# A change to a kernel

A Trainium2 kernel in raw Bass. Each change is traced through the code before it is run; then its result is given, and at the end why.

## The inputs

From the reference program:

~~~python
kernel_name = 'mk_seq_preln_d1_jaxref_r8_572a75'
~~~

The reference program's inputs, by name, type and shape:

~~~text
L0_attn_x: float32 [8, 1024, 128]
L0_attn_Wq: float32 [1024, 128]
L0_attn_Wk: float32 [1024, 128]
L0_attn_Wv: float32 [1024, 128]
L0_attn_Wg: float32 [8, 128]
L0_attn_bg: float32 [8]
L0_attn_Wdl: float32 [96, 128]
L0_attn_Lparam: float32 [8, 12]
L0_attn_Wo: float32 [128, 1024]
L0_attn_ln_g: float32 [128]
L0_attn_ln_b: float32 [128]
L0_ffn_Wg: float32 [128, 8]
L0_ffn_bg: float32 [8]
L0_ffn_We: float32 [8, 128, 128]
L0_ffn_be: float32 [8, 128]
~~~

## The kernel

This version passes the check below. Parts that the changes do not touch are left out, as marked.

~~~python
from contextlib import ExitStack
import numpy as np
import concourse.bass as bass
from concourse import mybir
P = 128
B, T, D = 8, 1024, 128
H = 8
LV = 12
E = 8
NC = T // P
NH = B * H
NLV = 11
# ... lines 13 to 20 left out
NLOG = LV * H + H
# ... lines 22 to 33 left out
NT = sum(NC - j for j in range(NC))
BIAS_AT = [sum(NC - k for k in range(d)) for d in range(NC)]
GROUPS = []
for _lo in (0, T // 2):
    for _j in range(NC):
        _a = max(_j * P, _lo)
        if _a < _lo + T // 2:
            GROUPS.append((_j, _a, _lo + T // 2))
NG = len(GROUPS)
FIRST_OF = [[_a // (T // 2) for _j, _a, _b in GROUPS].index(f) for f in range(2)]
UNITS = [[(0, 0, 8)], [(1, 1, 7)], [(2, 2, 6)], [(4, 4, 4), (5, 5, 3)], [(3, 3, 5)]]
NU = len(UNITS)
CONST = {}
_at = 0
for _name, _n in (("ma0", NTA * P), ("ma1", NTA * P), ("mb1", NTB * P), ("mb2", NTB * P), ("mb4", NTB * P),
                  ("m9", P), ("m10", P), ("ident", P), ("tri", P), ("suf", P), ("first", E), ("off", TA)):
# ... lines 50 to 54 left out
def constants():
# ... lines 56 to 60 left out
    def put(name, a):
        lo, hi = CONST[name]
        a = a.reshape(a.shape[0], -1)
        out[:a.shape[0], lo:hi] = a
# ... lines 65 to 85 left out
    out[:, CONST["first"][0]:CONST["first"][1]] = E - np.arange(E)
    return out
def program(nc, x, Wq, Wk, Wv, Wg, bg, Wdl, Lparam, Wo, ln_g, ln_b, fWg, fbg, fWe, fbe, masks, table, out):
    m_dram = nc.dram_tensor("m_scratch", [H, P, 2, P], F32, kind="Internal").ap()
    n_dram = nc.dram_tensor("n_scratch", [H // 2, P, 2, 2, P], F32, kind="Internal").ap()
    ea_dram = nc.dram_tensor("ea_scratch", [B, H * LOW, 2, T], F16, kind="Internal").ap()
    eb_dram = nc.dram_tensor("eb_scratch", [B, H * HIGH, 2, T], F16, kind="Internal").ap()
    with ExitStack() as outer:
        def sb(name, shape, dt=F32):
            return outer.enter_context(nc.sbuf_tensor(name, shape, dt))
        cst = sb("cst", [P, NCST - NMASK])
        mask = sb("mask", [P, NMASK], F16)
        rows = sb("rows", [P, NLOG + 2 * P + E])
# ... lines 99 to 113 stand in the diff
Q_U, NV = 2, 4
FULL = [g for g, (_j, _a, _b) in enumerate(GROUPS) if _b - _a == P]
SPLIT = [g for g in range(NG) if g not in FULL]
FULL_KEYS = [GROUPS[g][0] for g in FULL]
SLOTS = H * NG
HALF = T // 2
HC = NC // 2
NA_ROWS = LOW * H
NE_ROWS = NLV * H
HALF_B = TB // 2
LAST_XB = (5, 13)
NGATE = 18
CHAIN_TILE = 6
# ... lines 127 to 132 left out
PE_MORE = {9: [('Y', 0)], 24: [('Y', 1)], 66: [('T', 0)], 80: [('Z', 0), ('T', 1)], 124: [('X', 0)], 128: [('Z', 1)],
# ... lines 134 to 137 left out
DVE_MORE = {16: [('t_stat', 2), ('t_stat', 1), ('t_stat', 0)], 20: [('t_stat', 3)], 21: [('o', 1)],
# ... lines 139 to 142 left out
            192: [('softplus', 1), ('guard', 0)], 200: [('sums', 0)], 204: [('log', 0)], 208: [('up', 1)],
# ... lines 144 to 147 left out
ACT_MORE = {2: [('y', 0)], 33: [('y', 1)], 41: [('t_apply', 0)], 44: [('t_apply', 1), ('t_apply', 3)],
            54: [('t_apply', 2)], 66: [('t_high', 0)], 88: [('t_high', 1)], 116: [('apply2', 0)],
            124: [('x_high', 0), ('apply2', 3)], 134: [('x_high', 1)], 144: [('abs', 0)], 145: [('num', 0)],
            149: [('exp', 0)], 158: [('ln', 0)], 190: [('lnl', 0)], 214: [('l_high', 0)], 240: [('l_high', 1)]}
# ... lines 152 to 155 left out
TOKEN_PIECES = ("T", "Z", "G", "EL")
AUX_KINDS = ("q", "v", "Y", "T", "Z", "X", "L", "G", "EL", "H")
LAST_TAKER = {"Y": (ACT_MORE, "y"), "T": (DVE_MORE, "t_low"), "Z": (DVE_MORE, "z"), "G": (DVE_MORE, "sums"),
# ... lines 159 to 175 left out
FIRST_PIECES = [("C", 0, 0), ("R", 0, 0), ("T", 0, 0), ("T", 0, 1), ("Z", 0, 0), ("Z", 0, 1), ("G", 0, 0),
                ("EL", 0, 0), ("EL", 0, 1), ("q", 0, 0), ("q", 0, 1), ("v", 0, 0), ("v", 0, 1), ("v", 0, 2), ("v", 0, 3),
                ("q", 1, 0), ("q", 1, 1)]
LAST_PIECES = [("Y", B - 1, 0), ("Y", B - 1, 1), ("X", B - 1, 0), ("X", B - 1, 1), ("L", B - 1, 0)]
LAST_SIDE = ((3,), (2, 3))
LAST_CHAIN = 5
AUX_AT = {}
_count, _until = [0, 0], [-1000, -999]
_order = [(p, -99 + _i) for _i, p in enumerate(FIRST_PIECES)]
_order += [p for _n in range(NH) for _g in range(4 * NG) for p in slot_pieces(_n, _g)]
_order += [(p, 4 * NH * NG + _i) for _i, p in enumerate(LAST_PIECES)]
for _p, _at in _order:
    _k = 0 if _until[0] < _until[1] else 1
    AUX_AT[_p] = (len(AUX_AT), _k, _count[_k])
    _count[_k] += 1
# ... lines 191 to 197 stand in the diff
        def pb(name, shape):
            return ctx.enter_context(nc.psum_tensor(name, shape, F32))
        def sem(name):
            return ctx.enter_context(nc.semaphore(name))
        xt_hi = [sb(f"xt_hi{k}", [P, T], F32R) for k in range(2)]
        xt_lo = [sb(f"xt_lo{k}", [P, T], F32R) for k in range(2)]
        mt = [sb(f"mt{k}", [P, 2, P], F32R) for k in range(2)]
        nt = sb("nt", [P, 2, 2, P], F32R)
        ra = [sb(f"ra{k}", [P, NTA, TA, NC], F16) for k in range(2)]
        rb = [sb(f"rb{k}", [KB, NTB, TB, NC], F16) for k in range(2)]
        q_hi = [sb(f"q_hi{k}", [P, T], F32R) for k in range(2)]
        q_lo = [sb(f"q_lo{k}", [P, T], F32R) for k in range(2)]
        q_full = [sb(f"q_full{k}", [P, 2 * P]) for k in range(2)]
        x_full = [sb(f"x_full{k}", [P, 2 * P]) for k in range(2)]
        v_all = sb("v_all", [P, 2, 3, NC, P], F32R)
        v_hi, v_lo = v_all[:, 0], v_all[:, 1]
        v_full = sb("v_full", [P, 3, len(FULL), P])
        w_all = sb("w_all", [P, 2 * NT * P])
        w = [w_all[:, k * NT * P:(k + 1) * NT * P].rearrange("p (i n) -> p i n", n=P) for k in range(2)]
        a_all = sb("a_all", [P, NA * 512])
        a = [a_all[:, k * 512:(k + 1) * 512] for k in range(NA)]
        a_hi = [sb(f"a_hi{k}", [P, 512], F32R) for k in range(NA)]
        a_lo = [sb(f"a_lo{k}", [P, 512], F32R) for k in range(NA)]
        bias = [sb(f"bias{k}", [P, H, NT]) for k in range(2)]
        onesq = sb("onesq", [P, P])
        mhalf, mhalf_exp = sb("mhalf", [P, NC]), sb("mhalf_exp", [P, NC])
# ... lines 224 to 229 stand in the diff
        t_rs, e_rs1, e_rs2 = (sb(f"{k}_rs", [P, NC]) for k in ("t", "e1", "e2"))
        t_sh, e_sh1, e_sh2 = (sb(f"{k}_sh", [P, NC]) for k in ("t", "e1", "e2"))
        z = sb("z", [P, NC, NLOG])
        lz = sb("lz", [P, NC, NLOG])
        gd = sb("gd", [P, NC, H])
        sums = sb("sums", [P, 3, NC, H])
        run = sb("run", [P, NC, H])
        late = sb("late", [P, 2, T])
        x2t = sb("x2t", [P, 2, T], F32R)
        yx, yn = (late[:, k, :].rearrange("p (i c) -> p i c", c=P) for k in range(2))
        x2t_hi, x2t_lo = x2t[:, 0, :], x2t[:, 1, :]
        gl = [sb(f"gl{k}", [P, NC, E]) for k in range(8)]
        gm = [sb(f"gm{k}", [P, NC]) for k in range(6)]
        yt = late[:, 0, :]
        def first_use(at, n, rows_=P):
            return w_all[0:rows_, at:at + n]
        WD = H * P
# ... lines 247 to 253 stand in the diff
        be8 = first_use(W1 + 2 * WD + 4 * E, P, E)
        we_v = we.rearrange("p (e c) -> p e c", e=E)
        wcr = first_use(W1 + 4 * WD, P, NLOG)
        row1 = first_use(W1 + 4 * WD + P, NLOG + 2 * P + E, 1)
        m_two, n_two = (two[:, :, :].rearrange("p a n -> p (a n)").rearrange("p (h k n) -> p h k n", h=H, k=2)
                        for two in (late, x2t))
        o_ps = pb("o_ps", [P, T])
        s_ps = pb("s_ps", [P, 2, 512])
        l_ps = pb("l_ps", [P, 2, 512])
        aux = pb("aux", [P, 2, 512])
        pm = pn = o_ps
        l2_ps = o_ps[:, :].rearrange("p (f c) -> p f c", f=2)
        last_banks = [s_ps[:, 0, :], s_ps[:, 1, :], l_ps[:, 0, :], l_ps[:, 1, :], o_ps[:, 0:512], o_ps[:, 512:], aux[:, 0, :],
                      aux[:, 1, :]]
        NB = len(last_banks)
        side = [w_all[:, k * T:(k + 1) * T].rearrange("p (i c) -> p i c", c=P) for k in range(3)]
        pt = s_ps[:, :, :].rearrange("p a n -> p (a n)")
        mask_in, n_in = sem("mask_in"), sem("n_in")
        s_qk, s_vo, s_we, s_cst, s_ones = (sem(n) for n in ("s_qk", "s_vo", "s_we", "s_cst", "s_ones"))
        s_lw, s_row, s_exp = sem("s_lw"), sem("s_row"), sem("s_exp")
        s_m, s_wot, s_wotc, s_n, s_wet = (sem(n) for n in ("s_m", "s_wot", "s_wotc", "s_n", "s_wet"))
        s_hi, s_lo, s_mst, s_nst = (sem(n) for n in ("s_hi", "s_lo", "s_mst", "s_nst"))
        s_cat, s_rows, s_fwg, s_wes, s_wetc = (sem(n) for n in ("s_cat", "s_rows", "s_fwg", "s_wes", "s_wetc"))
        ra_in, rb_in, m_in = ([sem(f"{n}{k}") for k in range(2)] for n in ("ra_in", "rb_in", "m_in"))
        l_mm, w_done, zeroed = sem("l_mm"), sem("w_done"), sem("zeroed")
        s_mm, a_done, a_hi_done, a_lo_done = sem("s_mm"), sem("a_done"), sem("a_hi_done"), sem("a_lo_done")
        q_full_done, x_full_done = sem("q_full_done"), sem("x_full_done")
# ... lines 281 to 287 stand in the diff
        out_done = [sem(f"out_done{f}") for f in range(2)]
        RA_IN, RB_IN, EL = TA * 16, TB * 16, 4 * 16
        lng = rows[:, NLOG:NLOG + P]
        lnb = rows[:, NLOG + P:NLOG + 2 * P]
        fb = rows[:, NLOG + 2 * P:NLOG + 2 * P + E]
        halves = [slice(f * HC, (f + 1) * HC) for f in range(2)]
        def bank(piece):
            return aux[:, AUX_AT[piece][1], :]
        def freed(piece):
            return aux_free[AUX_AT[piece][1]]
        def wait_full(eng, piece):
            eng.wait_ge(aux_full, AUX_AT[piece][0] + 1)
        def wait_taken(eng, piece):
            eng.wait_ge(freed(piece), AUX_AT[piece][2] + 1)
# ... lines 302 to 314 left out
        def over_experts(col):
            return col[:, :, None].broadcast_to([P, NC, E])
        def permuted(src, r0, r1, q, f):
            return src[r0:r1, :].rearrange("r (q t i) -> r q t i", q=q, i=NC)[:, :, :, f * HC:(f + 1) * HC]
        def per_head(t_):
            return t_.rearrange("p (h c) -> p h c", h=H)
# ... lines 321 to 324 left out
        def load_ra(eng, n, qs):
            b, h = divmod(n, H)
            for q in qs:
                eng.dma_start(ra[n % 2][q * 2 * LOW:(q + 1) * 2 * LOW, :, q, :],
                              ea_dram[b, h * LOW:(h + 1) * LOW, :, q * T // TA:(q + 1) * T // TA]
                              .rearrange("l r (t i) -> (l r) t i", i=NC)).then_inc(ra_in[n % 2], 16)
        def load_rb(eng, n, qs):
            b, h = divmod(n, H)
            for q in qs:
                eng.dma_start(rb[n % 2][q * 2 * HIGH:(q + 1) * 2 * HIGH, :, q, :],
                              eb_dram[b, h * HIGH:(h + 1) * HIGH, :, q * T // TB:(q + 1) * T // TB]
# ... lines 336 to 339 left out
        def mean_var(dve, b, part, stats, mv, ve, s_st, s_mv, s_ve):
# ... lines 341 to 344 left out
            dve.tensor_tensor(mv[:, 1, tiles], even, odd, ALU.add).then_inc(s_mv, 1)
            dve.tensor_tensor(mv[:, 2, tiles], even, odd, ALU.subtract).then_inc(s_mv, 1)
            dve.tensor_tensor(mv[:, 3, tiles], stats[:, tiles, 2], stats[:, tiles, 5], ALU.add).then_inc(s_mv, 1)
            dve.wait_ge(s_mv, base + 3)
            dve.tensor_scalar(mv[:, 0, tiles], mv[:, 1, tiles], -0.5, None, ALU.mult).then_inc(s_mv, 1)
            dve.scalar_tensor_tensor(mv[:, 4, tiles], mv[:, 2, tiles], 0.25, mv[:, 2, tiles], ALU.mult,
                                     ALU.mult).then_inc(s_mv, 1)
            dve.tensor_scalar(mv[:, 5, tiles], mv[:, 3, tiles], 1.0 / D, EPS, ALU.mult, ALU.add).then_inc(s_mv, 1)
            dve.wait_ge(s_mv, base + MEAN_VAR)
            dve.tensor_tensor(ve[:, tiles], mv[:, 4, tiles], mv[:, 5, tiles], ALU.add).then_inc(s_ve, parts(part))
        def pool_mean_var(pool, b, stats, mv, ve, s_st, s_mv, s_ve):
            base = b * MEAN_VAR
            pool.wait_ge(s_st, NC * (b + 1))
            pool.tensor_tensor(mv[:, 1, :], stats[:, :, 1], stats[:, :, 4], ALU.add).then_inc(s_mv, 1)
            pool.tensor_tensor(mv[:, 3, :], stats[:, :, 2], stats[:, :, 5], ALU.add).then_inc(s_mv, 1)
            pool.wait_ge(s_mv, base + 2)
            pool.tensor_scalar(mv[:, 0, :], mv[:, 1, :], -0.5, None, ALU.mult).then_inc(s_mv, 1)
            pool.tensor_scalar(mv[:, 5, :], mv[:, 3, :], 1.0 / D, EPS, ALU.mult, ALU.add).then_inc(s_mv, 1)
            pool.wait_ge(s_mv, base + 4)
            pool.tensor_tensor(mv[:, 2, :], stats[:, :, 1], mv[:, 0, :], ALU.add).then_inc(s_mv, 1)
            pool.wait_ge(s_mv, base + 5)
            pool.tensor_tensor(mv[:, 4, :], mv[:, 2, :], mv[:, 2, :], ALU.mult).then_inc(s_mv, 1)
            pool.wait_ge(s_mv, base + MEAN_VAR)
            pool.tensor_tensor(ve[:, :], mv[:, 4, :], mv[:, 5, :], ALU.add).then_inc(s_ve, 2)
        def apply(eng, b, i0, dst, src, rs, sh, s_sh, s_dst):
            eng.wait_ge(s_sh, 2 * b + i0 // HC + 1)
            for i in range(i0, i0 + 2):
                eng.tensor_scalar(dst[:, i, :], src[:, i, :], rs[:, i:i + 1], sh[:, i:i + 1],
                                  ALU.mult, ALU.add).then_inc(s_dst, 1)
        def token_apply(eng, b, i0):
            apply(eng, b, i0, tx, tx, t_rs, t_sh, t["sh"], t[f"xn{i0 // HC}"])
        def second_apply(eng, b, i0):
            apply(eng, b, i0, yx, yn, e_rs2, e_sh2, e["sh2"], e[f"x2{i0 // HC}"])
        with nc.Block() as block:
            @block.sync
            def _(sp):
                def load_x(b):
                    if b:
                        sp.wait_ge(t["stored"], EL * b)
                    sp.dma_start(tx[:, :, :], x[b].rearrange("(i t) c -> t i c", i=NC)).then_inc(t["x_in"], 16)
# ... lines 385 to 396 left out
                def load_last_x():
                    sp.wait_ge(t["stored"], EL * B)
                    sp.wait_ge(e["xb"], 2 * (B - 1))
                    sp.dma_start(tx[:, :, :], x[B - 1].rearrange("(i t) c -> t i c", i=NC)).then_inc(e["x_in"], 16)
# ... lines 401 to 415 left out
                def load_residual(b):
                    wait_full(sp, ("Y", b, 1))
                    sp.dma_start(yx[:, :, :], x[b].rearrange("(i t) c -> t i c", i=NC)).then_inc(e["x_in"], 16)
# ... lines 419 to 493 left out
            def _(pool):
                def low_a(n, g):
# ... lines 496 to 498 left out
                    pool.tensor_tensor(a_lo[r][:, 0:t1 - t0], a[r][:, 0:t1 - t0], a_hi[r][:, 0:t1 - t0].bitcast(F32),
                                       ALU.subtract).then_inc(a_lo_done, 1)
                def deviation(b, part, ve, rs, s_ve, s_rs):
                    tiles = tiles_of(part)
                    pool.wait_ge(s_ve, upto(b, part))
                    pool.tensor_tensor(rs[:, tiles], ve[:, tiles], mhalf[:, tiles], ALU.pow).then_inc(s_rs, parts(part))
                    pool.wait_ge(s_rs, upto(b, part))
                def token_deviation(b):
                    deviation(b, None, t_ve, t_rs, t["ve"], t["rs"])
                    pool.tensor_tensor(t_sh[:, :], t_mv[:, 0, :], t_rs[:, :], ALU.mult).then_inc(t["sh"], 2)
# ... lines 509 to 528 left out
                def shifted_x(b, f):
                    src = tx if b == B - 1 else yx
                    pool.wait_ge(e["x_in"], 16 * (b + 1))
# ... lines 532 to 538 left out
                def base(b, f):
# ... lines 540 to 546 left out
                    wait_taken(pool, ("T", b, f))
                    cols = slice(f * HALF, (f + 1) * HALF)
                    pool.tensor_tensor(yt[:, cols], xt_hi[b % 2][:, cols].bitcast(F32), xt_lo[b % 2][:, cols].bitcast(F32),
# ... lines 550 to 564 left out
                def more(b, place):
                    for kind, i in POOL_MORE.get(place, ()):
                        if kind == "t_dev" and b + 1 < B:
                            pool_mean_var(pool, b + 1, t_st, t_mv, t_ve, t["st"], t["mv"], t["ve"])
# ... lines 569 to 618 left out
            def _(act):
                def exps(n, u):
# ... lines 621 to 623 left out
                    if h == 0 and u == 0:
                        act.wait_ge(t["bias"], NC * (b + 1))
                    slot = 0
                    for d, i0, cnt in UNITS[u]:
                        l_tiles = l_region(n, u)[:, :, slot * HF:(slot + cnt) * HF].rearrange("p f (c i) -> p f c i", i=cnt)
                        slot += cnt
                        for i in range(i0, i0 + cnt):
                            for dd in (range(d, i + 1) if d == 5 else (d,)):
                                j = i - dd
                                last = act.activation(
                                    w[k][:, W_AT[j] + dd, :].rearrange("p (f c) -> p f c", f=2),
                                    l_tiles[:, :, :, i - i0], ACT.Exp,
                                    bias=bias[b % 2][:, h, BIAS_AT[dd] + j:BIAS_AT[dd] + j + 1])
                    last.then_inc(w_done, 1)
                def high_v(p, u):
                    piece = ("v", p, u)
                    r = v_ring(p)[0]
                    wait_full(act, piece)
                    if 2 * u + 1 in FULL_KEYS:
                        act.activation(v_full[:, r, FULL_KEYS.index(2 * u + 1), :],
                                       bank(piece)[:, 2 * P:4 * P].rearrange("p (e n) -> p e n", e=2),
                                       ACT.Copy).then_inc(v_full_done, 1)
                    act.activation(v_hi[:, r, 2 * u:2 * u + 2, :].rearrange("p e j n -> p j e n"),
                                   bank(piece).rearrange("p (j e n) -> p j e n", j=2, e=2),
                                   ACT.Copy).then_inc(v_hi_done, 1)
                def high_a(n, g):
                    j, t0, t1 = GROUPS[g]
                    r = (n * NG + g) % NA
                    act.wait_ge(a_done, n * NG + g + 1)
# ... lines 653 to 658 stand in the diff
                                   ACT.Copy).then_inc(x_full_done, 1)
                    act.activation(xt_hi[b % 2][:, f * HALF:(f + 1) * HALF], bank(("T", b, f)), ACT.Copy).then_inc(t["hi"], 1)
                def token_abs(b):
                    for f in range(2):
                        wait_taken(act, ("Z", b, f))
                    act.activation(lz[:, :, :], z[:, :, :], ACT.Abs).then_inc(t["abs"], 1)
                def token_exp(b):
                    act.wait_ge(t["abs"], b + 1)
                    act.activation(lz[:, :, :], lz[:, :, :], ACT.Exp, scale=-1.0).then_inc(t["exp"], 1)
                def token_ln(b):
                    act.wait_ge(t["exp"], b + 1)
                    act.activation(lz[:, :, :], lz[:, :, :], ACT.Ln, bias=1.0).then_inc(t["ln"], 1)
                def level_ln(b):
                    act.wait_ge(t["lamc"], b + 1)
                    act.activation(lz[:, :, 0:NE_ROWS], z[:, :, 0:NE_ROWS], ACT.Ln).then_inc(t["lnl"], 1)
                def level_high(b, f):
                    piece = ("EL", b, f)
                    wait_full(act, piece)
                    for r0, r1, q in EL_ROWS:
                        act.activation(permuted(elt_hi, r0, r1, q, f),
                                       bank(piece)[r0:r1, :].rearrange("r (i t q) -> r q t i", q=q, i=HC),
                                       ACT.Copy).then_inc(t["el_hi"], 1)
                def take_y(b, f):
# ... lines 682 to 684 left out
                    act.activation(yn[:, halves[f], :].rearrange("p i c -> p (i c)"), bank(("Y", b, f)),
                                   ACT.Copy).then_inc(freed(("Y", b, f)), 1)
                def token_shift(b, i0):
                    act.wait_ge(t["sh"], 2 * b + i0 // HC + 1)
                    for i in range(i0, i0 + 2):
                        act.activation(tx[:, i, :], tx[:, i, :], ACT.Identity, bias=t_sh[:, i:i + 1],
                                       scale=t_rs[:, i:i + 1]).then_inc(t[f"xn{i0 // HC}"], 1)
                def second_shift(b, i0):
                    act.wait_ge(e["sh2"], 2 * b + i0 // HC + 1)
                    for i in range(i0, i0 + 2):
                        act.activation(yx[:, i, :], yn[:, i, :], ACT.Identity, bias=e_sh2[:, i:i + 1],
                                       scale=e_rs2[:, i:i + 1]).then_inc(e[f"x2{i0 // HC}"], 1)
                def high_x2(b, f):
                    wait_full(act, ("X", b, f))
                    act.activation(x2t_hi[:, f * HALF:(f + 1) * HALF], bank(("X", b, f)), ACT.Copy).then_inc(e["hi"], 1)
# ... lines 700 to 709 left out
                def more(b, place):
                    for kind, i in ACT_MORE.get(place, ()):
                        if kind == "t_high" and b + 1 < B:
                            token_high(b + 1, i)
                        if kind == "abs" and b + 1 < B:
                            token_abs(b + 1)
                        if kind == "exp" and b + 1 < B:
                            token_exp(b + 1)
                        if kind == "ln" and b + 1 < B:
                            token_ln(b + 1)
                        if kind == "lnl" and b + 1 < B:
# ... lines 721 to 733 left out
                act.dma_start(wcr[0:LV * H, :], Wdl).then_inc(s_lw, 16)
                act.dma_start(wcr[LV * H:NLOG, :], Wg).then_inc(s_lw, 16)
                act.dma_start(be8, fbe).then_inc(s_lw, 16)
                for at, n, src in ((0, LV * H, Lparam.rearrange("(a h) l -> a (h l)", a=1)),
                                   (LV * H, H, bg.rearrange("(a h) -> a h", a=1)),
                                   (NLOG, P, ln_g.rearrange("(a h) -> a h", a=1)),
                                   (NLOG + P, P, ln_b.rearrange("(a h) -> a h", a=1)),
                                   (NLOG + 2 * P, E, fbg.rearrange("(a h) -> a h", a=1))):
                    act.dma_start(row1[0:1, at:at + n], src).then_inc(s_row, 16)
                act.dma_start(fwg, fWg).then_inc(s_row, 16)
# ... lines 744 to 746 left out
                token_exp(0)
                token_ln(0)
                act.wait_ge(s_wot, 1)
                act.activation(wot, pt, ACT.Copy).then_inc(s_wotc, 1)
                level_ln(0)
                for f in range(2):
                    level_high(0, f)
                act.wait_ge(t["el_hi"], 4)
                store_el_part(act, 0, 0)
                act.wait_ge(s_n, 1)
                act.activation(n_two[:, :, 0, :], per_head(pn[:, :]), ACT.Copy).then_inc(s_hi, 1)
                act.activation(mhalf_exp[:, :], mhalf[:, :], ACT.Exp).then_inc(s_exp, 1)
                act.wait_ge(t["stored"], EL)
# ... lines 760 to 766 stand in the diff
                act.wait_ge(s_rows, 1)
                act.wait_ge(s_wetc, 2)
                for n in range(NH):
                    b, h = divmod(n, H)
                    for place in range(4 * NG):
                        g = place // 4
                        if place % 4 == 1 and g in SPLIT:
                            high_a(n, g)
                        if place % 4 == 2 and g in U_AT and n + 1 < NH:
                            exps(n + 1, U_AT[g])
                        if n % 2 and place in V_HIGH and n + 1 < NH:
                            high_v((n + 1) // 2, V_HIGH[place])
                        more(b, 4 * NG * h + place)
# ... lines 780 to 793 left out
            def _(dve):
                def take_q(n, u):
                    piece = ("q", n, u)
                    cols = slice(u * HALF, (u + 1) * HALF)
                    wait_full(dve, piece)
                    dve.tensor_copy(q_hi[n % 2][:, cols], bank(piece)).then_inc(q_hi_done, 1)
                    dve.wait_ge(q_hi_done, Q_U * n + u + 1)
                    dve.tensor_copy(q_full[n % 2][:, u * P:(u + 1) * P], bank(piece)[:, HALF - P:]).then_inc(q_full_done, 1)
                    dve.wait_ge(q_full_done, Q_U * n + u + 1)
                    dve.tensor_tensor(q_lo[n % 2][:, cols], bank(piece), q_hi[n % 2][:, cols].bitcast(F32),
                                      ALU.subtract).then_inc(freed(piece), 1)
                def low_v(p, u):
# ... lines 806 to 809 left out
                    dve.tensor_tensor(v_lo[:, r, 2 * u:2 * u + 2, :].rearrange("p e j n -> p j e n"),
                                      bank(piece).rearrange("p (j e n) -> p j e n", j=2, e=2),
                                      v_hi[:, r, 2 * u:2 * u + 2, :].bitcast(F32).rearrange("p e j n -> p j e n"),
                                      ALU.subtract).then_inc(freed(piece), 1)
                def first_v(u):
# ... lines 815 to 817 left out
                    if 2 * u + 1 in FULL_KEYS:
                        dve.tensor_copy(v_full[:, r, FULL_KEYS.index(2 * u + 1), :],
                                        bank(piece)[:, 2 * P:4 * P].rearrange("p (e n) -> p e n", e=2)).then_inc(v_full_done, 1)
                    dve.tensor_copy(v_hi[:, r, 2 * u:2 * u + 2, :].rearrange("p e j n -> p j e n"),
                                    bank(piece).rearrange("p (j e n) -> p j e n", j=2, e=2)).then_inc(v_hi_done, 1)
# ... lines 823 to 834 left out
                def take_o(b, f):
                    dve.wait_ge(o_done, 2 * b + f + 1)
                    dve.wait_ge(y_base, 2 * b + f + 1)
                    cols = slice(f * HALF, (f + 1) * HALF)
                    dve.tensor_tensor(yt[:, cols], o_ps[:, cols], yt[:, cols], ALU.add).then_inc(y_done, 1)
                def statistics(src, stats, i0, s_st):
                    for i in range(i0, i0 + 2):
                        dve.bn_stats(stats[:, i, :], src[:, i, :]).then_inc(s_st, 1)
                def token_statistics(b, i0):
                    dve.wait_ge(t["x_in"], 16 * (b + 1))
                    statistics(tx, t_st, i0, t["st"])
                def token_mean(b):
                    mean_var(dve, b, None, t_st, t_mv, t_ve, t["st"], t["mv"], t["ve"])
# ... lines 848 to 853 stand in the diff
                                      ALU.subtract).then_inc(freed(piece), 1)
                def add_biases(b, f):
                    piece = ("Z", b, f)
                    wait_full(dve, piece)
                    dve.tensor_tensor(z[:, halves[f], :], bank(piece)[:, 0:HC * NLOG].rearrange("p (i n) -> p i n", i=HC),
                                      over(rows[:, 0:NLOG], NLOG, HC), ALU.add).then_inc(freed(piece), 1)
                def softplus(b, f):
                    dve.wait_ge(t["ln"], b + 1)
                    dve.scalar_tensor_tensor(z[:, halves[f], :], z[:, halves[f], :], 0.0, lz[:, halves[f], :], ALU.max,
                                             ALU.add).then_inc(t["lam"], 1)
                def guard(b):
                    dve.wait_ge(t["lam"], 2 * (b + 1))
                    dve.tensor_scalar(gd[:, :, :], z[:, :, LV * H:NLOG], -1.0, None, ALU.mult).then_inc(t["g"], 1)
                    dve.tensor_scalar(z[:, :, 0:NE_ROWS], z[:, :, 0:NE_ROWS], 1e-19, None, ALU.max).then_inc(t["lamc"], 1)
                by_head = sums[:, :, :, :].rearrange("p k i h -> p k h i")
                def take_sums(b):
# ... lines 870 to 872 left out
                    dve.tensor_copy(sums[:, :, :, :].rearrange("p k i h -> p (k i h)"),
                                    bank(piece)[:, 0:3 * NC * H]).then_inc(freed(piece), 1)
                    wait_taken(dve, piece)
                    dve.tensor_scalar(bias[k][:, :, 0:NC], by_head[:, 0], -1.0, -FLOOR, ALU.mult, ALU.min).then_inc(t["bias"], 1)
                    dve.tensor_scalar(run[:, :, :], sums[:, 0], FLOOR, None, ALU.max).then_inc(t["run"], 1)
                    dve.tensor_copy(bias[k][:, :, BIAS_AT[1]:BIAS_AT[1] + NC - 1],
                                    by_head[:, 1, :, 0:NC - 1]).then_inc(t["bias"], 1)
                def decays(b):
                    k = b % 2
                    for d in range(2, NC):
                        n = NC - d
                        dve.wait_ge(t["bias"], b * NC + d)
                        dve.tensor_tensor(bias[k][:, :, BIAS_AT[d]:BIAS_AT[d] + n],
                                          bias[k][:, :, BIAS_AT[d - 1]:BIAS_AT[d - 1] + n],
                                          by_head[:, 2, :, d - 1:NC - 1], ALU.add).then_inc(t["bias"], 1)
                def level_logs(b, f):
                    i0 = f * HC
                    dve.wait_ge(t["lnl"], b + 1)
                    dve.wait_ge(t["run"], b + 1)
                    for l0, l1, at in ((0, LOW, 0), (LOW, NLV, NA_ROWS)):
                        n_l = l1 - l0
                        dve.tensor_tensor(z[:, i0:i0 + HC, at:at + n_l * H].rearrange("p i (h l) -> p i l h", h=H),
                                          lz[:, i0:i0 + HC, l0 * H:l1 * H].rearrange("p i (l h) -> p i l h", h=H),
                                          run[:, i0:i0 + HC, None, :].broadcast_to([P, HC, n_l, H]),
                                          ALU.add).then_inc(t["ell"], 1)
                def low_logs(b, f):
                    piece = ("EL", b, f)
                    for part, (r0, r1, q) in enumerate(EL_ROWS):
                        dve.wait_ge(t["el_hi"], b * 4 + f * 2 + part + 1)
                        dve.tensor_tensor(permuted(elt_lo, r0, r1, q, f),
                                          bank(piece)[r0:r1, :].rearrange("r (i t q) -> r q t i", q=q, i=HC),
                                          permuted(elt_hi, r0, r1, q, f),
                                          ALU.subtract).then_inc(freed(piece) if part else t["el_lo"], 1)
# ... lines 906 to 914 left out
                def last_sums(f):
# ... lines 916 to 918 left out
                    for i in range(f * HC, (f + 1) * HC):
                        dve.wait_ge(e["r0"], NC * b + i + 1)
                        last = dve.scalar_tensor_tensor(yn[:, i, :], yn[:, i, :], e_rs1[:, i:i + 1], tx[:, i, :], ALU.mult,
# ... lines 922 to 952 left out
                def low_x2(b, f):
                    piece = ("X", b, f)
                    cols = slice(f * HALF, (f + 1) * HALF)
                    dve.wait_ge(e["hi"], 2 * b + f + 1)
                    dve.tensor_tensor(x2t_lo[:, cols], bank(piece), x2t_hi[:, cols].bitcast(F32),
                                      ALU.subtract).then_inc(freed(piece), 1)
                def gates(b, step):
# ... lines 960 to 965 left out
                    place = over(c("first"), E, NC)
# ... lines 967 to 972 left out
                    if step == 0:
                        piece = ("L", b, 0)
                        wait_full(dve, piece)
                        two = bank(piece)[:, 0:2 * NC * E].rearrange("p (i k e) -> p i k e", i=NC, k=2)
                        link(dve.tensor_tensor(gl[3][:, :, :], two[:, :, 0, :], over(fb, E, NC), ALU.add))
                        dve.tensor_tensor(gl[0][:, :, :], two[:, :, 1, :], gl[3][:, :, :], ALU.add).then_inc(freed(piece), 1)
                        wait_taken(dve, piece)
                        link(dve.tensor_reduce(gm[0][:, :], gl[0][:, :, :], AX, ALU.max))
                        link(dve.tensor_tensor(gl[1][:, :, :], gl[0][:, :, :], over_experts(gm[0]), ALU.subtract))
# ... lines 982 to 994 left out
                def add_up(b, hh):
# ... lines 996 to 1002 left out
                    for acc, k, need in turns:
# ... lines 1004 to 1007 left out
                        if (f, k) == (0, 3):
                            ins = dve.tensor_scalar(acc[:, i, :], bank(piece)[:, k * P:(k + 1) * P], gl[0][:, i, ex:ex + 1],
                                                    None, ALU.mult)
                        else:
                            ins = dve.scalar_tensor_tensor(acc[:, i, :], bank(piece)[:, k * P:(k + 1) * P],
                                                           gl[0][:, i, ex:ex + 1], acc[:, i, :], ALU.mult, ALU.add)
                        ins.then_inc(freed(piece) if last else e["chain"], 1)
                def more(b, place):
                    for kind, i in DVE_MORE.get(place, ()):
# ... lines 1017 to 1026 left out
                        if kind == "sums" and b + 1 < B:
# ... lines 1028 to 1037 left out
                            first_statistics(b - 1, 2 * i)
                        if kind == "stat2" and b:
                            second_statistics(b - 1, 2 * i)
                        if kind == "x_low" and b:
                            low_x2(b - 1, i)
                        if kind == "gate" and b:
                            gates(b - 1, i)
                        if kind == "up" and b:
                            add_up(b - 1, i)
                dve.memset(onesq[:, :], 1.0).then_inc(ready, 1)
                dve.wait_ge(s_cst, 16)
                for i0 in range(0, NC, 2):
                    token_statistics(0, i0)
# ... lines 1051 to 1065 stand in the diff
                                pr[:, 0:LV * H].rearrange("p (h l) -> p l h", h=H)).then_inc(s_rows, 1)
                dve.tensor_copy(rows[:, LV * H:], pr[:, LV * H:NLOG + 2 * P + E]).then_inc(freed(("R", 0, 0)), 1)
                for i0 in range(0, HC, 2):
                    token_apply(dve, 0, i0)
                for f in range(2):
                    token_low(0, f)
                dve.wait_ge(s_rows, 1)
                wait_taken(dve, ("R", 0, 0))
                for f in range(2):
                    add_biases(0, f)
                dve.tensor_copy(fwg2[:, 0:E], fwg).then_inc(s_fwg, 1)
                dve.wait_ge(s_fwg, 1)
                dve.tensor_tensor(fwg2[:, E:], fwg, fwg2[:, 0:E].bitcast(F32), ALU.subtract).then_inc(s_fwg, 1)
# ... lines 1079 to 1084 left out
                dve.scalar_tensor_tensor(m_two[:, :, 1, :].bitcast(F32R), per_head(pm[:, :]), float(SCALE), m_two[:, :, 0, :], ALU.mult,
                                         ALU.subtract).then_inc(s_lo, 1)
# ... lines 1087 to 1093 left out
                dve.tensor_tensor(n_two[:, :, 1, :], per_head(pn[:, :]), n_two[:, :, 0, :].bitcast(F32), ALU.subtract).then_inc(s_lo, 1)
# ... lines 1095 to 1101 left out
                dve.scalar_tensor_tensor(we_v, shift_e[:, :, None].broadcast_to([P, E, P]), 1.0 / D, we_v, ALU.mult,
# ... lines 1103 to 1106 left out
                dve.tensor_copy(wet_hi[:, :], pt).then_inc(s_wetc, 1)
                dve.wait_ge(s_wetc, 1)
                dve.tensor_tensor(wet_lo[:, :], pt, wet_hi[:, :].bitcast(F32), ALU.subtract).then_inc(s_wetc, 1)
# ... lines 1110 to 1146 left out
            def _(pe):
                def three(o, a_hi, a_lo, hi, lo):
                    pe.matmul(o, a_hi, hi, start=True, stop=False)
                    pe.matmul(o, a_hi, lo, start=False, stop=False)
                    return pe.matmul(o, a_lo, hi, start=False, stop=True)
# ... lines 1152 to 1190 left out
                def scores(n, g):
# ... lines 1192 to 1205 left out
                    three(s_ps[:, g % 2, 0:t1 - t0], xt_hi[b % 2][:, keys], xt_lo[b % 2][:, keys],
# ... lines 1207 to 1232 left out
                def claim(piece):
                    if AUX_AT[piece][2]:
                        pe.wait_ge(freed(piece), AUX_AT[piece][2])
                    return bank(piece)
                def query(n, u):
                    o = claim(("q", n, u))
                    xk = n // H % 2
                    cols = slice(u * HALF, (u + 1) * HALF)
                    if u == 0:
                        pe.wait_ge(m_in[n % 2], 16 * (n // 2 + 1))
                    if n % H == 0:
                        wait_taken(pe, ("T", n // H, u))
                    three(o, mt[n % 2][:, 0, :], mt[n % 2][:, 1, :], xt_hi[xk][:, cols],
                          xt_lo[xk][:, cols]).then_inc(aux_full, 1)
                def value(p, u):
# ... lines 1248 to 1252 left out
                    for jj in range(2):
                        keys = slice((2 * u + jj) * P, (2 * u + jj + 1) * P)
                        last = three(o[:, jj * 2 * P:(jj + 1) * 2 * P], xt_hi[xk][:, keys], xt_lo[xk][:, keys], n_hi, n_lo)
                    last.then_inc(aux_full, 1)
                def turn_y(b, f):
                    o = claim(("Y", b, f))
                    pe.wait_ge(y_done, 2 * b + f + 1)
                    for i in range(HC):
                        last = pe.transpose(o[:, i * P:(i + 1) * P], yt[:, (f * HC + i) * P:(f * HC + i + 1) * P], c("ident"))
                    last.then_inc(aux_full, 1)
                def turn_x(b, f):
                    o = claim(("T", b, f))
                    pe.wait_ge(t[f"xn{f}"], HC * (b + 1))
                    for i in range(HC):
                        last = pe.transpose(o[:, i * P:(i + 1) * P], tx[:, f * HC + i, :], c("ident"))
# ... lines 1268 to 1278 stand in the diff
                    pe.wait_ge(t["g"], b + 1)
                    gv = gd[:, :, :].rearrange("p i h -> p (i h)")
                    for f, lhs in enumerate((c("tri"), c("suf"), onesq[:, :])):
                        last = pe.matmul(o[:, f * NC * H:(f + 1) * NC * H], lhs, gv, start=True, stop=True)
                    last.then_inc(aux_full, 1)
                def turn_logs(b, f):
                    o = claim(("EL", b, f))
                    pe.wait_ge(t["ell"], 4 * b + 2 * (f + 1))
                    for i in range(HC):
                        last = pe.transpose(o[0:NE_ROWS, i * P:(i + 1) * P], z[:, f * HC + i, 0:NE_ROWS], c("ident"))
                    last.then_inc(aux_full, 1)
                def turn_x2(b, f):
                    o = claim(("X", b, f))
# ... lines 1292 to 1295 left out
                def gate_logits(b):
# ... lines 1297 to 1299 left out
                    for i in range(NC):
                        if i % HC == 0:
                            wait_taken(pe, ("X", b, i // HC))
                        tok = slice(i * P, (i + 1) * P)
                        both = o[:, 2 * i * E:(2 * i + 2) * E]
                        pe.matmul(both, x2t_hi[:, tok], fwg2[:, :], start=True, stop=True, skip_group_check=True)
                        last = pe.matmul(both[:, 0:E], x2t_lo[:, tok], fwg2[:, 0:E], start=False, stop=True,
                                         skip_group_check=True)
                    last.then_inc(aux_full, 1)
                def experts(b, hh):
                    o = claim(("H", b, hh))
                    i, f = divmod(hh, 2)
                    tok = slice(i * P, (i + 1) * P)
                    cols = slice(f * HALF, (f + 1) * HALF)
                    if b == 0 and hh == 0:
                        pe.wait_ge(s_wetc, 2)
                    three(o, x2t_hi[:, tok], x2t_lo[:, tok], wet_hi[:, cols], wet_lo[:, cols]).then_inc(aux_full, 1)
                def last_experts(hh):
# ... lines 1318 to 1326 left out
                    tok = slice(i * P, (i + 1) * P)
                    cols = slice(f * HALF, (f + 1) * HALF)
                    three(last_banks[hh % NB], x2t_hi[:, tok], x2t_lo[:, tok], wet_hi[:, cols],
                          wet_lo[:, cols]).then_inc(e["h_full"], 1)
                def piece(kind, n, i):
# ... lines 1332 to 1337 left out
                    if kind == "T":
# ... lines 1339 to 1351 left out
                def turn_level_weights():
                    o = claim(("C", 0, 0))
                    pe.transpose(o[:, 0:NLOG], wcr, c("ident")[0:NLOG, 0:NLOG])
                    pe.transpose(o[:, NLOG:NLOG + E], be8, c("ident")[0:E, 0:E]).then_inc(aux_full, 1)
                def spread_rows():
                    o = claim(("R", 0, 0))
                    fb_at = NLOG + 2 * P
                    pe.matmul(o[:, 0:fb_at + E], ones[0:1, :], row1, start=True, stop=True, skip_group_check=True)
                    pe.matmul(o[:, fb_at:fb_at + E], minus, fwg, start=False, stop=True,
# ... lines 1361 to 1380 left out
                def turn_expert_weights():
                    pe.wait_ge(s_wes, 3)
                    for k in range(E):
                        cols = slice(k * P, (k + 1) * P)
                        last = pe.transpose(pt[:, cols], we[:, cols], c("ident"))
                    last.then_inc(s_wet, 1)
                def keep_busy(o, count):
                    for _ in range(count):
                        pe.matmul(o, mask[:, 0:P], mask[:, 0:4 * P], start=True, stop=True, skip_group_check=True)
                pe.wait_ge(s_cst, 16)
                pe.wait_ge(s_lw, 48)
                turn_level_weights()
                pe.wait_ge(s_ones, 2)
                pe.wait_ge(s_row, 16 * 6)
# ... lines 1395 to 1401 stand in the diff
                turn_out_weights()
                pe.wait_ge(ready, 2)
                decay_sums(0)
                for f in range(2):
                    turn_logs(0, f)
                value_weights()
                for u in range(Q_U):
                    query(0, u)
                pe.wait_ge(mask_in, 16)
                keep_busy(s_ps[:, 1, :], 7)
                for u in range(2):
                    value(0, u)
                for u in range(NU):
# ... lines 1415 to 1425 left out
                keep_busy(bank(("q", 1, 0)), 10)
# ... lines 1427 to 1450 left out
def kernel(**inputs):
# ... lines 1452 to 1464 left out
    args.append(nc.dram_tensor("out_0", [B, T, D], F32, kind="ExternalOutput").ap())
# ... lines 1466 to 1468 left out
~~~

## The check

Each version is built for the chip and then run in the instruction-level simulator with its race detector on. The run must end, and the outputs must be finite and agree with the reference within bounds. A version can fail by a data race, a semaphore race, a deadlock, NaN or inf, wrong values, a read of memory that it has not written, or a refusal by the build. The simulator fills memory that was never written with NaN and refuses most reads of bytes that still belong to an earlier tile. The race detector takes semaphore waits and drains, with what follows from them, as order. Queue order serves between TensorE's matmuls and transposes, except in the row-tile case below; on another engine it does not order a compute instruction's write after an earlier compute instruction's read, whatever the distance. It also counts as data races, when nothing orders them, two engines on one PSUM bank and 32-partition quadrant, reads included; two matmuls from different row tiles of one tiling mode into one bank and quadrant; and two Pool instructions in which different Q7 cores both read or both write the same 16 partitions, the cores being counted from each operand's start partition. A wait on an engine's compute instruction covers its earlier compute instructions. Most reads of SBUF or PSUM bytes last written under another tensor's name are refused, padding included.

## Change 1, to the kernel above

~~~diff
--- before.py
+++ after.py
@@ -99,15 +99,14 @@
         wet_hi = sb("wet_hi", [P, E * P], F32R)
         wet_lo = sb("wet_lo", [P, E * P], F32R)
         fwg2 = sb("fwg2", [P, 2 * E], F32R)
-        wcat_hi = sb("wcat_hi", [P, NLOG], F32R)
-        wcat_lo = sb("wcat_lo", [P, NLOG], F32R)
+        wcat = sb("wcat", [P, NLOG])
         def c(name, rows_=P):
             return cst[0:rows_, CONST[name][0] - NMASK:CONST[name][1] - NMASK]
         def m(name, rows_=P):
             return mask[0:rows_, CONST[name][0]:CONST[name][1]]
         main_stage(nc, x, Wq, Wk, Wv, Wg, bg, Wdl, Lparam, Wo, ln_g, ln_b, fWg, fbg, fWe, fbe, masks, table, out,
                    m_dram, n_dram, ea_dram, eb_dram, cst, mask, m, c, rows,
-                   wet_hi, wet_lo, fwg2, wcat_hi, wcat_lo)
+                   wet_hi, wet_lo, fwg2, wcat)
 MEAN_VAR = 6
 LAG = 5
 NA = LAG + 1
@@ -191,7 +190,7 @@
     _until[_k] = _at
 def main_stage(nc, x, Wq, Wk, Wv, Wg, bg, Wdl, Lparam, Wo, ln_g, ln_b, fWg, fbg, fWe, fbe, masks, table, out,
                m_dram, n_dram, ea_dram, eb_dram, cst, mask, m, c, rows,
-               wet_hi, wet_lo, fwg2, wcat_hi, wcat_lo):
+               wet_hi, wet_lo, fwg2, wcat):
     with ExitStack() as ctx:
         def sb(name, shape, dt=F32):
             return ctx.enter_context(nc.sbuf_tensor(name, shape, dt))
@@ -224,6 +223,7 @@
         tx = sb("tx", [P, NC, P])
         elt_hi = tx[:, 0:HC, :].bitcast(F16).rearrange("p i c -> p (i c)")[0:NE_ROWS]
         elt_lo = tx[:, HC:NC, :].bitcast(F16).rearrange("p i c -> p (i c)")[0:NE_ROWS]
+        xt_all = tx[:, :, :].rearrange("p i c -> p (i c)")
         t_st, e_st1, e_st2 = (sb(f"{k}_st", [P, NC, 6]) for k in ("t", "e1", "e2"))
         t_mv, e_mv1, e_mv2 = (sb(f"{k}_mv", [P, 6, NC]) for k in ("t", "e1", "e2"))
         t_ve, e_ve1, e_ve2 = (sb(f"{k}_ve", [P, NC]) for k in ("t", "e1", "e2"))
@@ -247,7 +247,7 @@
         wq, wk, wo = (first_use(i * WD, WD) for i in range(3))
         wot = a_all[:, 0:WD]
         ones, minus = (first_use(at, P) for at in (4 * WD, 3 * WD))
-        wcr_t, fwg = first_use(4 * WD + 2 * P, NLOG), first_use(4 * WD + 2 * P + NLOG, E)
+        fwg = first_use(4 * WD + 2 * P, E)
         W1 = NT * P
         wv, we = (first_use(W1 + i * WD, WD) for i in range(2))
         be_t, wsum, shift_e = (first_use(W1 + 2 * WD + i * E, E) for i in range(3))
@@ -281,7 +281,7 @@
         q_hi_done, v_hi_done, v_full_done = sem("q_hi_done"), sem("v_hi_done"), sem("v_full_done")
         o_done, y_done, y_base, ready = sem("o_done"), sem("y_done"), sem("y_base"), sem("ready")
         aux_full, aux_free = sem("aux_full"), [sem(f"aux_free{k}") for k in range(2)]
-        t = {k: sem(f"t_{k}") for k in ("x_in st mv ve rs sh xn0 xn1 hi abs exp ln lam g lamc sums run bias lnl ell el_hi "
+        t = {k: sem(f"t_{k}") for k in ("x_in st mv ve rs sh xn0 xn1 xt hi abs exp ln lam g lamc sums run bias lnl ell el_hi "
                                         "el_lo stored").split()}
         e = {k: sem(f"e_{k}") for k in ("x_in xb st1 mv1 ve1 rs1 r0 r1 x1 st2 mv2 ve2 rs2 ms2 sh2 x20 x21 hi gate gexp gates "
                                         "chain total last h_full h_act h_chain side").split()}
@@ -653,6 +653,7 @@
                     act.activation(a_hi[r][:, 0:t1 - t0], a[r][:, 0:t1 - t0], ACT.Copy).then_inc(a_hi_done, 1)
                 def token_high(b, f):
                     wait_full(act, ("T", b, f))
+                    act.activation(xt_all[:, f * HALF:(f + 1) * HALF], bank(("T", b, f)), ACT.Copy).then_inc(t["xt"], 1)
                     if b >= 2:
                         act.wait_ge(y_done, 2 * (b - 1))
                     act.activation(x_full[b % 2][:, f * P:(f + 1) * P], bank(("T", b, f))[:, HALF - P:],
@@ -760,7 +761,8 @@
                 act.wait_ge(zeroed, 4)
                 load_ra(act, 0, range(TA // 2, TA))
                 load_rb(act, 0, range(HALF_B))
-                act.wait_ge(s_cat, 4)
+                act.wait_ge(s_cat, 2)
+                wait_taken(act, ("C", 0, 0))
                 act.wait_ge(s_fwg, 2)
                 for u in range(NU):
                     exps(0, u)
@@ -848,6 +850,7 @@
                 def token_low(b, f):
                     piece = ("T", b, f)
                     cols = slice(f * HALF, (f + 1) * HALF)
+                    dve.wait_ge(t["xt"], 2 * b + f + 1)
                     dve.wait_ge(t["hi"], 2 * b + f + 1)
                     dve.wait_ge(x_full_done, 2 * b + f + 1)
                     dve.tensor_tensor(xt_lo[b % 2][:, cols], bank(piece), xt_hi[b % 2][:, cols].bitcast(F32),
@@ -1051,15 +1054,10 @@
                 token_mean(0)
                 wait_full(dve, ("C", 0, 0))
                 pc = bank(("C", 0, 0))
-                dve.tensor_copy(wcr_t[:, 0:LV * H].rearrange("p (l h) -> p l h", h=H),
+                dve.tensor_copy(wcat[:, 0:LV * H].rearrange("p (l h) -> p l h", h=H),
                                 pc[:, 0:LV * H].rearrange("p (h l) -> p l h", h=H)).then_inc(s_cat, 1)
                 dve.tensor_copy(be_t, pc[:, NLOG:NLOG + E]).then_inc(s_cat, 1)
-                dve.tensor_copy(wcr_t[:, LV * H:], pc[:, LV * H:NLOG]).then_inc(freed(("C", 0, 0)), 1)
-                wait_taken(dve, ("C", 0, 0))
-                dve.wait_ge(s_cat, 2)
-                dve.tensor_copy(wcat_hi[:, :], wcr_t).then_inc(s_cat, 1)
-                dve.wait_ge(s_cat, 3)
-                dve.tensor_tensor(wcat_lo[:, :], wcr_t, wcat_hi[:, :].bitcast(F32), ALU.subtract).then_inc(s_cat, 1)
+                dve.tensor_copy(wcat[:, LV * H:], pc[:, LV * H:NLOG]).then_inc(freed(("C", 0, 0)), 1)
                 wait_full(dve, ("R", 0, 0))
                 pr = bank(("R", 0, 0))
                 dve.tensor_copy(rows[:, 0:LV * H].rearrange("p (l h) -> p l h", h=H),
@@ -1268,11 +1266,10 @@
                     last.then_inc(aux_full, 1)
                 def token_logits(b, f):
                     o = claim(("Z", b, f))
-                    wait_taken(pe, ("T", b, f))
+                    pe.wait_ge(t["xt"], 2 * b + f + 1)
                     for i in range(HC):
                         tok = slice((f * HC + i) * P, (f * HC + i + 1) * P)
-                        last = three(o[:, i * NLOG:(i + 1) * NLOG], xt_hi[b % 2][:, tok], xt_lo[b % 2][:, tok],
-                                     wcat_hi[:, :], wcat_lo[:, :])
+                        last = pe.matmul(o[:, i * NLOG:(i + 1) * NLOG], xt_all[:, tok], wcat[:, :], start=True, stop=True)
                     last.then_inc(aux_full, 1)
                 def decay_sums(b):
                     o = claim(("G", b, 0))
@@ -1395,7 +1392,8 @@
                 spread_rows()
                 for f in range(2):
                     turn_x(0, f)
-                pe.wait_ge(s_cat, 4)
+                pe.wait_ge(s_cat, 2)
+                wait_taken(pe, ("C", 0, 0))
                 for f in range(2):
                     token_logits(0, f)
                 query_weights()
~~~

### Trace

1. The hunks, in the diff's order:
   - Allocation, call and signature: `wcat_hi`/`wcat_lo` (F32R, [128, 104]) become one fp32 `wcat`.
   - `xt_all` is a flat fp32 [128, 1024] view of `tx`.
   - `wcr_t` goes, and `fwg` moves to `w_all` column `4 * WD + 2 * P`.
   - Semaphore `t["xt"]` is added.
   - `token_high` gains a ScalarE copy from bank T into `xt_all`, half f.
   - The ScalarE start waits for `s_cat` 2 and for piece C taken.
   - `token_low` gains a wait on `t["xt"]`.
   - VectorE start: C goes straight into `wcat`; the split and its waits go.
   - `token_logits` waits on `t["xt"]` and issues one fp32 matmul per tile instead of three.
   - The TensorE start waits for `s_cat` 2 and C taken.

2. `wcat` contents. `NLOG` = 12*8 + 8 = 104. The first copy fills columns 0:96 permuted as (l h), the third fills 96:104 from `pc[:, LV * H:NLOG]`. All 104 columns are written under the name `wcat` before any read, in the same column order that `wcr_t` had. The footprint drops from two 416-byte rows to one, so space is no question.

3. Does the new wait cover all of `wcat`? The increments are: copy 1 gives `s_cat` 1, the `be_t` copy gives `s_cat` 2, and copy 3 increments `freed(("C", 0, 0))`. TensorE runs `pe.wait_ge(s_cat, 2)` and `wait_taken(pe, ("C", 0, 0))`. C is the first piece placed: `_until` starts at [-1000, -999], so k = 0 and its count is 0, and the wait is `aux_free[0]` >= 1. Can another increment meet that 1? The next piece in bank 0 has count 1, and `claim` waits for `freed(piece)` >= 1 before TensorE writes it, so its taker comes later. Copy 3 alone meets the wait, and that wait covers copies 1 and 2. No semaphore race; no waited value exceeds the two remaining `s_cat` increments among printed lines.

4. Removed VectorE waits. `wait_taken(dve, C)`, `s_cat` 2 and `s_cat` 3 served the `wcr_t` split, which is gone. Did one of them also serve `be_t` for a later VectorE read? The lines that form `shift_e` are left out. They come after the printed `dve.wait_ge(s_rows, 1)`, whose incrementing instruction is a VectorE copy issued after the `be_t` copy. A wait on an engine's compute instruction covers its earlier compute instructions, so `be_t` is settled by then. The R copies write `rows`, disjoint from `wcat`.

5. `fwg` at its new place. WD = 1024, so `fwg` covers columns 4352:4360. `ones` is 4096:4224, `minus` 3072:3200, `wo` ends at 3072, and W1 = 36*128 = 4608 begins the next group. Nothing printed overlaps. Its DMA increments `s_row`; TensorE waits `s_row` 96 before `spread_rows`, so the bytes are written. `w[0]` covers 0:4608, so `exps(0, u)` overwrites `fwg`: ScalarE waits `s_fwg` 2, which follows both VectorE reads. TensorE's read in `spread_rows` is closed too, since VectorE waits for R full before those increments. With `wcr_t` gone, no reader of 4360:4464 needs the old `s_cat` 4.

6. The write of `xt_all` over `tx`: does it destroy unread tokens? `turn_x(b, f)` reads `tx[:, f * HC + i, :]`, i = 0..3, thus tiles 0..3 for f = 0 and 4..7 for f = 1. `token_high(b, f)` writes columns f*512:(f+1)*512, exactly those four tiles. It first runs `wait_full(act, ("T", b, f))`, met by the last transpose's increment. TensorE matmuls complete in program order, so the other three reads are done. Half 0 is overwritten before `turn_x(b, 1)`, but that reads only tiles 4..7. The statistics read `tx` earlier: st, mv, ve, rs, sh, apply, xn, TensorE, `aux_full` form a semaphore chain up to the ScalarE write. It closes for both halves.

7. When is `xt_all` overwritten? `elt_hi` occupies tiles 0..3 and `elt_lo` tiles 4..7, both over `tx`. `level_high(b, 0)` writes `elt_hi` only after EL(b, 0) is full. Could Z(b, 1) still be reading? EL transposes wait for `t["ell"]`, which follows `t["lnl"]` and `t["run"]`, which follow the softplus of both halves and so both Z pieces. Thus all `token_logits` reads precede. `low_logs` waits on `t["el_hi"]`, later still. The next `load_x` waits `t["stored"]` >= 64*b, after the stores of those logs; `load_last_x` waits 64*8. The later bytes and their readers stay ordered.

8. Counts of `t["xt"]`. `token_high` runs f = 0, 1 for each batch, one increment each. First: b=0, f=0 waits 1. Middle: b=4, f=1 waits 10. Last: b=7, f=1 waits 16, of 16. Only ScalarE increments it, in order, so no value has two sources. The start calls of `token_high(0, f)` are in lines left out; `t["hi"]` already demanded the same count from that same function.

9. Deadlock? At batch-relative place 80, TensorE issues Z0 before T1. Z0 used to need T0 taken, which needed VectorE's `token_low`, which needed `t["hi"]`. The wait in its place needs only the first instruction of ScalarE's `token_high`, at place 66, which needs only T0 from TensorE's place 66. The dependence got shorter. `t["xt"]` is incremented before the `y_done` wait, so that wait cannot hold Z. VectorE's extra wait is met before `t["hi"]`.

10. Bank conflicts. ScalarE now reads bank T three times; `token_low` starts after `t["xt"]`, `t["hi"]` and `x_full_done`, then frees the bank. A later claimant waits for that free. Z no longer waits for T taken; if Z shared T's bank, `claim` would still wait for the previous holder's release, and if it lies in the other bank, `claim` waits for that one's. The Skill's PSUM page puts the collision at bank and quadrant, and different banks do not collide. Query still has `wait_taken(pe, ("T", n // H, u))` before it reads `xt_hi`/`xt_lo`.

11. Legality and values of the matmul. Stationary `xt_all[:, tok]` is [128, 128] fp32, moving `wcat` [128, 104] fp32, output 104 fp32 columns of PSUM. Both operands are plain fp32, as in the `decay_sums` matmul of `c("tri")` with `gd`. Four tiles use 416 of 512 columns. Each has `start=True, stop=True`. The Trainium skill's PSUM page says `first_mm` clears the whole bank's bits but not data; no later matmul here accumulates, so completed columns stand. Transposed fp32 tokens are copied unrounded, and the single fp32 product replaces hi*hi + hi*lo + lo*hi, with no loss expected.

12. All suspicions closed. The riskiest new access is ScalarE's write into `tx` under transposed tokens: `wait_full(act, ("T", b, f))` closes it from the front and the chain Z, softplus, `t["ell"]`, EL closes it behind. Remaining doubt lies only in lines left out, such as a further `s_cat` wait. The forecast is a pass.

Verdict before the run: it passes the check (chance of passing: 89 in 100).

### Result

The version passed the check. It also gave the right result on a Trainium2 chip.

## Why change 1 passed

A near version deadlocked:

~~~text
DeadlockException: Deadlock detected!
simulate(): machine quiescent with 36 timeline(s) still parked — deadlock:
  core 0 I-126: parked on SemWait { wait: SyncWait { sync_type: semaphore, id: 130, ant_name: Some("l_mm"), wait_mode: sem_ge_imm, wait_value: Some(5), wait_reg: None }, receive_overhead_ns: 0 }
  core 0 I-13933: parked on SemWait { wait: SyncWait { sync_type: semaphore, id: 131, ant_name: Some("w_done"), wait_mode: sem_ge_imm, wait_value: Some(1), wait_reg: None }, receive_overhead_ns: 29 }
[cut]
~~~

From that version to this one:

~~~diff
--- before.py
+++ after.py
@@ -762,5 +762,6 @@
                 load_ra(act, 0, range(TA // 2, TA))
                 load_rb(act, 0, range(HALF_B))
-                act.wait_ge(s_cat, 4)
+                act.wait_ge(s_cat, 2)
+                wait_taken(act, ("C", 0, 0))
                 act.wait_ge(s_fwg, 2)
                 for u in range(NU):
~~~

`exps(0, u)` could most easily have been stalled for ever by its own guard. Before the change `s_cat` rose to 4: two copies out of the C bank, the `wcat_hi` copy and the `wcat_lo` subtract. The change removes the last two, so the printed increments stop at 2. A `wait_ge` above the total can never be met.

The near version kept `act.wait_ge(s_cat, 4)`, which stops ScalarE before `exps(0, u)`. The run reported a quiescent machine with 36 parked timelines. The shown one on `w_done` for value 1 fits directly, because `last.then_inc(w_done, 1)` sits in `exps`. The one on `l_mm` for 5 is likely a consequence too. The visible part of the message does not print the `s_cat` wait, but it is the only line that the repair takes out, and the `wait_taken` that the repair adds cannot end a deadlock.

The passing version waits for 2 and for `("C", 0, 0)` taken, the increment that the third copy carries. The old value also kept `exps` off `wcr_t`, columns 4352 to 4456 inside `w[0]`; that buffer is gone.

The new write over `tx` is held by `wait_full(act, ("T", b, f))` in front and by the Z, softplus, `t["ell"]`, EL chain behind.

The trace in hindsight. The forecast was right. Step 3 decided it: two remaining `s_cat` increments against waits of 2, with C taken covering the third copy. Steps 6 and 7 closed the overwrite of `tx`. One remark in step 9 is too wide: that the `y_done` wait cannot hold Z. The `t["xt"]` copy of `token_high(b, 1)` comes after the `y_done` wait of `token_high(b, 0)` on the same engine, so that wait can hold Z(b, 1). The old code had the same dependence through `t["hi"]`, so the step's conclusion stands. Recounted against the code: 104 columns, `fwg` at 4352 to 4360, `w[0]` ending at 4608, and `t["xt"]` waits of 1, 10 and 16 out of 16. Step 4 rested partly on the left-out lines that form `shift_e`, and step 8 on the left-out start calls of `token_high(0, f)`. The pass settles those, and step 12's doubt about a further `s_cat` wait, for the simulator; the chip run separately gave the right result.

To carry over. When a change removes instructions that increment a semaphore, recount its total and compare every remaining wait on every engine, including waits that only guarded a buffer's reuse.
